# A change to a kernel

A Trainium2 kernel in raw Bass. Each change is traced through the code before it is run; then its result is given, and at the end why.

## The inputs

From the reference program:

~~~python
kernel_name = 'mk_sandwich_d2_jaxref_r8_7ec8b8'
~~~

The reference program's inputs, by name, type and shape:

~~~text
L0_attn_x: float32 [16, 256, 128]
L0_attn_in_proj_w: float32 [128, 512]
L0_attn_conv_w: float32 [256, 4]
L0_attn_conv_b: float32 [256]
L0_attn_x_proj_w: float32 [256, 40]
L0_attn_dt_proj_w: float32 [8, 256]
L0_attn_dt_proj_b: float32 [256]
L0_attn_A_log: float32 [256, 16]
L0_attn_D_param: float32 [256]
L0_attn_out_proj_w: float32 [256, 128]
L0_ffn_wq: float32 [128, 128]
L0_ffn_bq: float32 [128]
L0_ffn_wk: float32 [128, 128]
L0_ffn_bk: float32 [128]
L0_ffn_wv: float32 [128, 128]
L0_ffn_bv: float32 [128]
L0_ffn_wo: float32 [128, 128]
L0_ffn_bo: float32 [128]
L0_ffn_ln1_g: float32 [128]
L0_ffn_ln1_b: float32 [128]
L0_ffn_ln2_g: float32 [128]
L0_ffn_ln2_b: float32 [128]
L0_ffn_wr: float32 [128, 8]
L0_ffn_w1: float32 [8, 128, 512]
L0_ffn_b1: float32 [8, 512]
L0_ffn_w2: float32 [8, 512, 128]
L0_ffn_b2: float32 [8, 128]
L1_attn_W_qkv: float32 [128, 384]
L1_attn_b_qkv: float32 [384]
L1_attn_W_out: float32 [128, 128]
L1_attn_b_out: float32 [128]
L1_ffn_wqkv: float32 [2, 128, 1536]
L1_ffn_q_scale: float32 [2, 64]
L1_ffn_k_scale: float32 [2, 64]
L1_ffn_wo: float32 [2, 512, 128]
L1_ffn_ln_g: float32 [2, 128]
L1_ffn_ln_b: float32 [2, 128]
L1_ffn_w1: float32 [2, 128, 682]
L1_ffn_b1: float32 [2, 682]
L1_ffn_w2: float32 [2, 341, 128]
L1_ffn_b2: float32 [2, 128]
~~~

## The kernel

This version passes the check below. Parts that the changes do not touch are left out, as marked.

~~~python
from contextlib import ExitStack
import numpy as np
import concourse.bass as bass
from concourse import mybir
F32 = mybir.dt.float32
BF16 = mybir.dt.bfloat16
I32, U32 = mybir.dt.int32, mybir.dt.uint32
ALU = mybir.AluOpType
ACT = mybir.ActivationFunctionType
AX = mybir.AxisListType
P = 128
NB, T, C = 16, 256, 128
NTOK = NB * T
EPS = 1e-5
# ... lines 15 to 18 left out
def at_least(eng, sem, value):
    if not isinstance(value, int) or value > 0:
        eng.wait_ge(sem, value)
class Steps:
    def __init__(self, eng, sem, per=0):
        self.eng, self.sem, self.per, self.n, self.base = eng, sem, per, 0, 0
    def turn(self, t):
        assert self.n in (0, self.per), f"{self.n} steps in a turn, {self.per} stated"
        self.base, self.n = t * self.per, 0
# ... lines 28 to 38 left out
    def sb(self, name, shape, dt=F32):
        return self.ctx.enter_context(self.nc.sbuf_tensor(f"{self.tag}_{name}", shape, dt))
    def ps(self, name, shape=(P, 512), dt=F32):
        return self.ctx.enter_context(self.nc.psum_tensor(f"{self.tag}_ps_{name}", list(shape), dt))
    def sem(self, name):
        self.sems.append(self.signals.enter_context(self.nc.semaphore(f"{self.tag}_{name}")))
        return self.sems[-1]
# ... lines 46 to 52 left out
    for sem in sems:
# ... lines 54 to 163 left out
def phase_mamba(nc, w, after, signals, x_dram, x1_dram, slot_dram, y_dram, rows_dram):
    NG, GT, NCH, SQ = 8, 512, 4, 2
# ... lines 166 to 169 left out
    with ExitStack() as ctx:
# ... lines 171 to 175 left out
        conv_b = m.sb("conv_b", [P, H])
        xp_w = m.sb("xp_w", [P, H, 104])
        dt_w = m.sb("dt_w", [P, 256])
        dt_b = m.sb("dt_b", [P, H])
        a_neg = m.sb("a_neg", [P, H, NS])
        d_col = m.sb("d_col", [P, H])
        d_diag = m.sb("d_diag", [P, H, P])
        out_w = m.sb("out_w", [P, H, C])
        sel = m.sb("sel", [96, 32, P], BF16)
        mhalf = m.sb("mhalf", [P, NG * NCH])
        xt = m.sb("xt", [P, NG, NCH, C])
        void = m.sb("void", [P, FILL, ROW])
        stat = m.sb("stat", [P, NG * NCH, 6])
        mv = m.sb("mv", [P, NG * NCH, 2])
        ve, rstd, nmean, shift_in = (m.sb(n, [P, NG * NCH]) for n in ("ve", "rstd", "nmean", "shift_in"))
        xn = m.sb("xn", [P, NCH, C])
        xnT = m.sb("xnT", [P, SQ, T + KC - 1])
        u = [m.sb(f"u{i}", [P, H, GT]) for i in range(2)]
        gz = [m.sb(f"gz{i}", [P, H, GT]) for i in range(2)]
        dt = [m.sb(f"dt{i}", [P, H, SQ, T]) for i in range(2)]
        dtu = [m.sb(f"dtu{i}", [P, H, GT]) for i in range(2)]
        raw = m.sb("raw", [P, GT])
        bc = [m.sb(f"bc{i}", [96, GT], BF16) for i in range(2)]
        rest = m.sb("rest", [96, GT])
        mid = m.sb("mid", [96, GT], BF16)
        rest2 = m.sb("rest2", [96, GT])
        e_abs = m.sb("e_abs", [P, H, GT])
        above = m.sb("above", [P, H, GT])
        lnp = m.sb("lnp", [P, H, GT])
        brow = [m.sb(f"brow{i}", [P, 2, GT]) for i in range(RING)]
        bu = [m.sb(f"bu{i}", [P, H, GT]) for i in range(4)]
        hs = [m.sb(f"hs{i}", [P, H, GT]) for i in range(4)]
        prod = [m.sb(f"prod{i}", [P, H, GT]) for i in range(3)]
        yg = m.sb("yg", [P, H, GT])
        osb = m.sb("osb", [P, NCH, C])
        ostat = m.sb("ostat", [P, NCH, 6])
        omv = m.sb("omv", [P, NCH, 2])
# ... lines 213 to 218 stand in the diff
        y_ps = m.ps("y_ps", (P, H, GT))
        c_ps, pr = m.ps("c_ps"), m.ps("pr")
        w_in, id_in, conv_in = m.sem("w_in"), m.sem("id_in"), m.sem("conv_in")
        conv_rd, mhalf_rd = m.sem("conv_rd"), m.sem("mhalf_rd")
        x_in = [m.sem(f"x_in{i}") for i in range(2)]
        brow_in = [m.sem(f"brow_in{i}") for i in range(RING)]
        x1_out = after.x1_out
        pre_step, post_step, act_step = m.sem("pre_step"), m.sem("post_step"), m.sem("act_step")
        w_ready, a_exp = m.sem("w_ready"), m.sem("a_exp")
        var_ready, rstd_ready, xn_ready = m.sem("var_ready"), m.sem("rstd_ready"), m.sem("xn_ready")
        xT_ps, xT_sb, u_mm, u_sb, z_mm, z_sb = (m.sem(n) for n in ("xT_ps", "xT_sb", "u_mm", "u_sb", "z_mm", "z_sb"))
        bc_mm, raw_rd, rows_out = m.sem("bc_mm"), m.sem("raw_rd"), m.sem("rows_out")
        bc_hi, rest_rd, mid_rd, rest2_rd, bc_rd = (m.sem(n) for n in ("bc_hi", "rest_rd", "mid_rd", "rest2_rd", "bc_rd"))
        dt_mm, pos_rd, ln_sb, dt_rd, dtu_rd = (m.sem(n) for n in ("dt_mm", "pos_rd", "ln_sb", "dt_rd", "dtu_rd"))
        cc_mm, da_rd, bu_rd, scanned, prod_rd, y_acc = (m.sem(n) for n in ("cc_mm", "da_rd", "bu_rd", "scanned", "prod_rd", "y_acc"))
        skip_mm, yg_rd, out_mm, o_sb = m.sem("skip_mm"), m.sem("yg_rd"), m.sem("out_mm"), m.sem("o_sb")
# ... lines 235 to 240 stand in the diff
            def _(sp):
                lists = slot_dram.rearrange("(e q) n -> e q n", e=NE)
                yv = y_dram.rearrange("(i p r) n -> i p r n", p=P, r=FILL)
                def load(g, p):
                    at_least(sp, x_in[p], 8 * (g - p))
                    sp.dma_start(xt[:, g, :, :], xv[g]).then_inc(x_in[p], 16)
                def fill(i):
                    if i < NE * NFILL:
                        e, half = i // NFILL, i % NFILL
                        sv = lists[e][PIVOT - CAP:PIVOT + CAP].rearrange("(i p r) n -> i p r n", p=P, r=FILL)
                        sp.dma_start(sv[half], void[:, :, :]).then_inc(filled, 16)
                    else:
                        sp.dma_start(yv[i - NE * NFILL], void[:, :, 0:C]).then_inc(filled, 16)
                def keep_rows(g):
                    sp.wait_ge(raw_rd, g + 1)
                    at_least(sp, bu_rd, NS * (g - 1))
                    sp.dma_start(rows_dram[g % 2], raw[0:NS, :]).then_inc(rows_out, 16)
                def spread_rows(g, k):
                    i = NP * g + k
                    if k == 0:
                        sp.wait_ge(rows_out, 16 * (g + 1))
                    at_least(sp, bu_rd, 2 * (i - RING + 1))
                    sp.dma_start(brow[i % RING][:, :, :],
                                 rows_dram[g % 2][2 * k:2 * k + 2, :].partition_broadcast(P)).then_inc(brow_in[i % RING], 16)
                def store(g):
                    sp.wait_ge(on_rd, g + 1)
                    sp.dma_start(ov[g], xo[g]).then_inc(x1_out[g % 2], 16)
                sp.dma_start(xt[:, 0, :, :], xv[0]).then_inc(x_in[0], 16)
                sp.dma_start(ident[:, :], w["ident"]).then_inc(id_in, 16)
                sp.dma_start(in_w[:, :], w["L0_attn_in_proj_w"]).then_inc(conv_in, 16)
                sp.dma_start(convb[:, :, :].rearrange("p d k -> p (d k)"), w["conv_rep"]).then_inc(conv_in, 16)
                for dst, src in ((conv_b[:, :], w["conv_b_col"]),
                                 (xp_w[:, :, :], w["xp_w"]), (dt_w[96:104, :], w["L0_attn_dt_proj_w"]),
                                 (dt_b[:, :], w["dt_b_col"]), (a_neg[:, :, :], w["A_col"]),
                                 (d_col[:, :], w["D_col"]), (out_w[:, :, :], w["out_w"]),
                                 (sel[:, :, :], w["sel"])):
                    sp.dma_start(dst, src).then_inc(w_in, 16)
                for g in range(1, NG):
                    load(g, g % 2)
                sp.wait_ge(void_rd, 1)
                for g in range(NG):
                    keep_rows(g)
                    for k in range(NP):
                        spread_rows(g, k)
                        if g > 0 and k % 2 == 1:
                            fill(4 * (g - 1) + k // 2) if 4 * (g - 1) + k // 2 < NE * NFILL + NPAIR // (P * FILL) else None
                    if g == 0:
                        after.load(sp)
                    if g > 1:
                        store(g - 2)
                for g in range(NG - 2, NG):
                    store(g)
                sp.wait_ge(filled, 16 * (NE * NFILL + NPAIR // (P * FILL)))
            @block.gpsimd
            def _(pool):
                def pre_rstd(i, a, b):
                    ks = slice(a * NCH, b * NCH)
                    pool.wait_ge(var_ready, i + 1)
# ... lines 299 to 306 stand in the diff
                    nc.gpsimd.tensor_tensor(shift_out[:, :], onmean[:, :], orstd[:, :], ALU.mult).then_inc(orstd_ready, 1)
                def drive(g, p, s):
                    n = g * NS + s
                    i = NP * g + s // 2
                    if s == 0:
                        pool.wait_ge(dtu_rd, g + 1)
                    if s % 2 == 0:
                        pool.wait_ge(brow_in[i % RING], 16 * (i // RING + 1))
                    at_least(pool, scanned, n - 3)
                    b2 = brow[i % RING][:, s % 2, :].unsqueeze(1).to_broadcast([P, H, GT])
                    nc.gpsimd.tensor_tensor(bu[s % 4][:, :, :], dtu[p][:, :, :], b2, ALU.mult).then_inc(bu_rd, 1)
                def split(g, p):
                    pool.wait_ge(bc_hi, g + 1)
                    nc.gpsimd.tensor_tensor(rest[:, :], raw[0:96, :], bc[p][:, :], ALU.subtract).then_inc(rest_rd, 1)
                def split_low(g):
                    pool.wait_ge(mid_rd, g + 1)
                    at_least(pool, bc_rd, g)
                    nc.gpsimd.tensor_tensor(rest2[:, :], rest[:, :], mid[:, :], ALU.subtract).then_inc(rest2_rd, 1)
                def step_size(g, p):
                    pool.wait_ge(ln_sb, g + 1)
                    at_least(pool, da_rd, NS * (g - 1))
                    nc.gpsimd.tensor_tensor(dt[p][:, :, :, :].rearrange("p h q t -> p h (q t)"), above[:, :, :], lnp[:, :, :],
                                            ALU.add).then_inc(dt_rd, 2)
                def step_input(g, p):
                    pool.wait_ge(dt_rd, 2 * g + 2)
                    pool.wait_ge(u_sb, 2 * g + 2)
                    nc.gpsimd.tensor_tensor(dtu[p][:, :, :], dt[p][:, :, :, :].rearrange("p h q t -> p h (q t)"),
                                            u[p][:, :, :], ALU.mult).then_inc(dtu_rd, 1)
                def post_add(g):
                    pool.wait_ge(on_act, g + 1)
                    nc.gpsimd.tensor_tensor(xo[g], on[:, :, :], xt[:, g, :, :], ALU.add).then_inc(on_rd, 1)
                def body(g, p):
# ... lines 339 to 344 stand in the diff
                            post_add(g - 2)
                        if not last:
                            if s == 12:
                                split(g + 1, q)
                            if s == 14:
                                split_low(g + 1)
                            if s == 15:
# ... lines 352 to 357 stand in the diff
                                post_add(g - 1)
                pool.wait_ge(mhalf_rd, 1)
                pre_rstd(0, 0, 1)
                pre_rstd(1, 1, 2)
                pre_rstd(2, 2, NG)
                split(0, 0)
                split_low(0)
                for g in range(NG):
                    body(g, g % 2)
                post_rstd(NG - 1)
            @block.tensor
            def _(pe):
                def transposes(g):
                    pe.wait_ge(xn_ready, g + 1)
                    at_least(pe, o_sb, g - 2)
                    at_least(pe, z_sb, 2 * g)
                    for c in range(NCH):
                        last = pe.transpose(pr[:, c * P:(c + 1) * P], xn[:, c, :], ident[:, :])
                    last.then_inc(xT_ps, 1)
                def conv(g, j, taps, bank):
                    bank2 = bank.rearrange("p (q t) -> p q t", q=SQ)
                    if 0 in taps:
                        pe.wait_ge(xT_sb, g + 1)
                        if j == 1 and g > 0:
                            pe.wait_ge(u_sb, 2 * g + 1)
                    for k in taps:
                        last = pe.matmul(bank2, conv_w[:, k, j * P:(j + 1) * P], xnT[:, :, k:k + T],
                                         start=(k == 0), stop=(k == KC - 1))
                    if KC - 1 in taps:
                        last.then_inc(u_mm, 1)
                def gate_in(g, j, bank):
                    bank2 = bank.rearrange("p (q t) -> p q t", q=SQ)
                    if j == 0:
                        pe.wait_ge(pos_rd, 2 * g + 2)
                    elif g > 0:
                        pe.wait_ge(z_sb, 2 * g + 1)
                    pe.matmul(bank2, in_w[:, (j + 2) * P:(j + 3) * P], xnT[:, :, KC - 1:KC - 1 + T],
                              start=True, stop=True).then_inc(z_mm, 1)
                def project(g, p):
                    pe.wait_ge(u_sb, 2 * g + 2)
                    for h in range(H):
                        last = pe.matmul(pr[0:104, :], xp_w[:, h, :], u[p][:, h, :], start=(h == 0), stop=(h == 1))
# ... lines 400 to 425 left out
                def out_proj(g):
# ... lines 427 to 429 left out
                    at_least(pe, o_sb, g)
                    for c in range(NCH):
                        for h in range(H):
                            last = pe.matmul(pr[:, c * P:(c + 1) * P], yg[:, h, c * P:(c + 1) * P], out_w[:, h, :],
                                             start=(h == 0), stop=(h == 1))
                    last.then_inc(out_mm, 1)
                def body(g, p):
                    q = 1 - p
                    for i, s in enumerate(range(NS)):
# ... lines 439 to 443 left out
                        if g + 1 < NG:
                            if s == 0:
                                transposes(g + 1)
                            if s == 1:
                                conv(g + 1, 0, range(KC), pr[:, :])
                            if s == 3:
                                conv(g + 1, 1, (0, 1), pr[:, :])
                            if s == 4:
                                conv(g + 1, 1, (2, 3), pr[:, :])
                            if s == 5:
                                project(g + 1, q)
                            if s == 7:
                                step_size(g + 1, 0, pr[:, :])
                            if s == 8:
                                step_size(g + 1, 1, pr[:, :])
                            if s == 10:
                                gate_in(g + 1, 0, pr[:, :])
                            if s == 12:
                                gate_in(g + 1, 1, pr[:, :])
# ... lines 463 to 485 left out
            def _(act):
# ... lines 487 to 489 left out
                def pre_norm(g):
                    act.wait_ge(rstd_ready, min(g, 2) + 1)
                    at_least(act, xT_ps, g)
                    for c in range(NCH):
                        k = NCH * g + c
                        last = nc.scalar.activation(xn[:, c, :], xt[:, g, c, :], ACT.Identity,
                                                    bias=shift_in[:, k:k + 1], scale=rstd[:, k:k + 1])
                    last.then_inc(xn_ready, 1)
                def copy_xT(g):
                    act.wait_ge(xT_ps, g + 1)
                    at_least(act, z_mm, 2 * g)
                    nc.scalar.copy(xnT[:, :, KC - 1:], pr[:, :].rearrange("p (q t) -> p q t", q=SQ)).then_inc(xT_sb, 1)
                def silu(g, p, j, bank):
# ... lines 503 to 505 left out
                    nc.scalar.activation(u[p][:, j, :], bank, ACT.Silu, bias=conv_b[:, j:j + 1]).then_inc(u_sb, 1)
# ... lines 507 to 511 left out
                def keep_raw(g, p):
                    act.wait_ge(bc_mm, g + 1)
                    at_least(act, dt_mm, 2 * g)
                    at_least(act, rest_rd, g)
                    at_least(act, rows_out, 16 * g)
                    nc.scalar.copy(raw[0:104, :], pr[0:104, :]).then_inc(raw_rd, 1)
                def bc_high(g, p):
                    act.wait_ge(raw_rd, g + 1)
                    at_least(act, cc_mm, NS * (g - 1))
                    nc.scalar.copy(bc[p][:, :], raw[0:96, :]).then_inc(bc_hi, 1)
                def bc_mid(g, p):
                    act.wait_ge(rest_rd, g + 1)
                    nc.scalar.copy(mid[:, :], rest[:, :]).then_inc(mid_rd, 1)
                    nc.scalar.copy(bc[p][32:64, :], rest[32:64, :])
                def bc_low(g, p):
                    act.wait_ge(rest2_rd, g + 1)
                    nc.scalar.copy(bc[p][64:96, :], rest2[64:96, :]).then_inc(bc_rd, 1)
                def softplus_linear(g, h, bank):
                    if h == 0:
                        own.turn(g)
                    act.wait_ge(dt_mm, 2 * g + h + 1)
                    own.mark(nc.scalar.activation(e_abs[:, h, :], bank, ACT.Abs, bias=dt_b[:, h:h + 1]))
                    if h == 0:
                        at_least(act, dt_rd, 2 * g)
                    nc.scalar.activation(above[:, h, :], bank, ACT.Relu, bias=dt_b[:, h:h + 1]).then_inc(pos_rd, 1)
                def softplus_log(g):
                    own.settle()
                    own.mark(nc.scalar.activation(e_abs[:, :, :], e_abs[:, :, :], ACT.Exp, scale=-1.0))
                    own.settle()
                    nc.scalar.activation(lnp[:, :, :], e_abs[:, :, :], ACT.Ln, bias=1.0).then_inc(ln_sb, 1)
                def decay(g, p, s):
                    n = g * NS + s
                    if s == 0:
                        act.wait_ge(dt_rd, 2 * g + 2)
                    at_least(act, scanned, n - 1)
                    for h in range(H):
                        last = nc.scalar.activation(da[s % 2][:, h, :, 1:], dt[p][:, h, :, 1:], ACT.Exp,
                                                    scale=a_neg[:, h, s:s + 1])
                    last.then_inc(da_rd, 1)
# ... lines 551 to 557 stand in the diff
                    for c in range(NCH):
                        last = nc.scalar.activation(on[:, c, :], src[:, c * P:(c + 1) * P], ACT.Identity,
                                                    bias=shift_out[:, c:c + 1], scale=orstd[:, c:c + 1])
                    last.then_inc(on_act, 1)
                def body(g, p):
                    q = 1 - p
                    kept = osb[:, :, :].rearrange("p c n -> p (c n)")
                    for s in range(NS):
                        if s + AHEAD < NS:
# ... lines 567 to 573 stand in the diff
                                silu_gate(0, 0, 0, y_ps[:, 0, :])
                                silu_gate(0, 0, 1, y_ps[:, 1, :])
                                exp_and_log()
                            if s == 1:
                                copy_xT(g + 1)
                            if s == 4:
                                silu(g + 1, q, 0, pr[:, :])
                                exp_and_log()
                            if s == 5:
                                silu(g + 1, q, 1, pr[:, :])
                                exp_and_log()
                            if s == 6:
                                keep_raw(g + 1, q)
                            if s == 7:
                                bc_high(g + 1, q)
                            if s == 8:
                                softplus_linear(g + 1, 0, pr[:, :])
                            if s == 9:
                                bc_mid(g + 1, q)
                                softplus_linear(g + 1, 1, pr[:, :])
                            if s == 10:
                                softplus_log(g + 1)
                            if s == 11:
                                silu_gate(g + 1, q, 0, pr[:, :])
                                exp_and_log()
                            if s == 12:
                                bc_low(g + 1, q)
                            if s == 13:
                                silu_gate(g + 1, q, 1, pr[:, :])
                                exp_and_log()
                            if s == 14 and g + 2 < NG:
                                pre_norm(g + 2)
                            if s == 15 and g > 0:
                                copy_out(g - 1)
# ... lines 608 to 614 stand in the diff
                act.wait_ge(w_in, 16 * NW)
                nc.scalar.activation(a_neg[:, :, :], a_neg[:, :, :], ACT.Exp).then_inc(a_exp, 1)
                silu(0, 0, 0, y_ps[:, 0, :])
                pre_norm(1)
                silu(0, 0, 1, y_ps[:, 1, :])
                exp_and_log()
                keep_raw(0, 0)
                bc_high(0, 0)
                for h in range(H):
                    softplus_linear(0, h, y_ps[:, h, :])
                softplus_log(0)
                bc_mid(0, 0)
                act.wait_ge(w_ready, 1)
                decay(0, 0, 0)
                bc_low(0, 0)
                decay(0, 0, 1)
                for g in range(NG):
                    body(g, g % 2)
                post_norm(NG - 1, pr)
            @block.vector
            def _(dve):
                pre_own = Steps(dve, pre_step)
                post_own = Steps(dve, post_step, per=2 * NCH)
                dve.memset(mhalf[:, :], -0.5).then_inc(mhalf_rd, 1)
                dve.memset(xnT[:, :, 0:KC - 1], 0.0)
                for i in range(2):
                    dve.memset(da[i][:, :, :, 0:1], 0.0)
                def weights():
                    dve.wait_ge(conv_in, 32)
                    for k in range(KC):
                        ins = dve.tensor_tensor(conv_w[:, k, :], in_w[:, 0:256], convb[:, :, k], ALU.mult)
                    ins.then_inc(conv_rd, 1)
                    dve.wait_ge(id_in, 16)
                    dve.wait_ge(w_in, 16 * NW)
                    for h in range(H):
                        dve.tensor_scalar(d_diag[:, h, :], ident[:, :], d_col[:, h:h + 1], None, ALU.mult)
                    dve.wait_ge(a_exp, 1)
                    dve.tensor_scalar(a_neg[:, :, :], a_neg[:, :, :], -1.0, None, ALU.mult).then_inc(w_ready, 1)
# ... lines 653 to 655 left out
                def pre_stats(a, b):
                    ks = slice(a * NCH, b * NCH)
                    for g in range(a, b):
                        dve.wait_ge(x_in[g % 2], 16 * (g // 2 + 1))
                        for c in range(NCH):
                            pre_own.mark(dve.bn_stats(stat[:, NCH * g + c, :], xt[:, g, c, :]))
                    pre_own.settle(apart=True)
                    for k in range(a * NCH, b * NCH):
                        pre_own.mark(dve.bn_aggr(mv[:, k, :], stat[:, k, :]))
                    pre_own.settle()
                    dve.tensor_scalar(nmean[:, ks], mv[:, ks, 0], -1.0, None, ALU.mult)
                    dve.tensor_scalar(ve[:, ks], mv[:, ks, 1], EPS, None, ALU.add).then_inc(var_ready, 1)
                def step_size(g, p):
                    dve.wait_ge(ln_sb, g + 1)
                    at_least(dve, da_rd, NS * (g - 1))
                    at_least(dve, dtu_rd, g - 1)
                    dve.tensor_tensor(dt[p][:, :, :, :].rearrange("p h q t -> p h (q t)"), above[:, :, :], lnp[:, :, :],
                                      ALU.add).then_inc(dt_rd, 2)
                def step_input(g, p):
                    dve.wait_ge(dt_rd, 2 * g + 2)
                    dve.tensor_tensor(dtu[p][:, :, :], dt[p][:, :, :, :].rearrange("p h q t -> p h (q t)"),
                                      u[p][:, :, :], ALU.mult).then_inc(dtu_rd, 1)
                def scan(g, p, s):
                    n = g * NS + s
                    dve.wait_ge(da_rd, n + 1)
                    dve.wait_ge(bu_rd, n + 1)
                    at_least(dve, prod_rd, n - 3)
                    dve.tensor_tensor_scan(hs[s % 4][:, :, :].rearrange("p h t -> p (h t)"),
                                           da[s % 2][:, :, :, :].rearrange("p h q t -> p (h q t)"),
                                           bu[s % 4][:, :, :].rearrange("p h t -> p (h t)"), 0.0, ALU.mult, ALU.add).then_inc(scanned, 1)
                def times_c(g, s):
                    n, d = g * NS + s, NS * g + s
                    dve.wait_ge(cc_mm, d + 1)
                    dve.wait_ge(scanned, n + 1)
                    at_least(dve, y_acc, d - 2)
                    c2 = c_ps[:, :].unsqueeze(1).to_broadcast([P, H, GT])
                    dve.tensor_tensor(prod[d % 3][:, :, :], hs[s % 4][:, :, :], c2, ALU.mult).then_inc(prod_rd, 1)
                def gate(g, p):
                    dve.wait_ge(y_acc, NS * (g + 1))
# ... lines 695 to 702 stand in the diff
                    for c in range(NCH):
                        post_own.mark(dve.bn_aggr(omv[:, c, :], ostat[:, c, :]))
                    post_own.settle()
                    at_least(dve, orstd_ready, g)
                    dve.tensor_scalar(onmean[:, :], omv[:, :, 0], -1.0, None, ALU.mult)
                    dve.tensor_scalar(ove[:, :], omv[:, :, 1], EPS, None, ALU.add).then_inc(ovar_ready, 1)
                def post_add(g):
# ... lines 710 to 716 stand in the diff
                            gate(g - 1, 1 - p)
                        if s > 0:
# ... lines 719 to 728 stand in the diff
                weights()
                pre_stats(1, 2)
                pre_stats(2, NG)
                step_size(0, 0)
                step_input(0, 0)
                for g in range(NG):
                    body(g, g % 2)
                gate(NG - 1, 1)
                post_stats(NG - 1, pr)
                post_add(NG - 1)
    return m.sems
class Resident:
    def __init__(self, nc, ctx, signals, late_signals, w):
        m = Arena(nc, ctx, "aw", signals)
        self.arrived = m.sem("arrived")
        self.x1_out, self.xa_out = ([m.sem(f"{n}{i}") for i in range(2)] for n in ("x1_out", "xa_out"))
        self.placed = [nc.alloc_semaphore(f"placed{i}") for i in range(2)]
        self.ys_out = [nc.alloc_semaphore(f"ys_out{i}") for i in range(3)]
        self.sems = m.sems + self.placed + self.ys_out
        late = Arena(nc, ctx, "late", late_signals)
        self.win_arrived, self.x2_out = late.sem("win_arrived"), late.sem("x2_out")
        self.win_in = [late.sem(f"win_in{i}") for i in range(3)]
        self.late_sems = late.sems
        self.xn = m.sb("xn", [P, NTOK // P, C])
        self.best, self.which, self.row = (m.sb(n, [P, NTOK // P, k]) for n, k in (("best", NE), ("which", 2), ("row", 2)))
        self.begin, self.begin_i = m.sb("begin", [P, NE]), m.sb("begin_i", [P, NE], I32)
        self.sources = []
        def tile(name, shape, source):
            self.sources.append((m.sb(name, shape), w[source]))
            return self.sources[-1][0]
        self.ident = tile("ident", [P, P], "ident")
        self.wq, self.wk = tile("wq", [P, P], "wq_by_row"), tile("wk", [P, P], "wk_by_row")
        self.bq, self.bk = tile("bq", [P, 1], "bq_col"), tile("bk", [P, 1], "bk_col")
        self.wv, self.wo = tile("wv", [P, C], "L0_ffn_wv"), tile("wo", [P, C], "L0_ffn_wo")
        self.bv, self.bo = tile("bv", [P, C], "bv_row"), tile("bo", [P, C], "bo_row")
        self.wr = tile("wr", [P, 8], "L0_ffn_wr")
        self.g1, self.b1 = tile("g1", [P, 1], "ln1_g_col"), tile("b1", [P, 1], "ln1_b_col")
# ... lines 766 to 795 left out
def phase_attention(nc, t, experts, old, signals, w, xa_dram, qk_dram, slot_dram):
    NH, HD, G, J, HP = 16, 8, 4, 4, 32
    NCH = T // P
    LEAD = 6
    MBANK = (1, 1, 1, 0)
    with ExitStack() as ctx:
# ... lines 802 to 832 left out
        mask, before, place = (m.sb(n, [P, NCH, 2, NE]) for n in ("mask", "before", "place"))
# ... lines 834 to 858 left out
        with nc.Block() as block:
# ... lines 860 to 1126 left out
            def _(act):
                act.wait_ge(w_ready, 1)
                def ln_affine(b):
                    act.wait_ge(hT_mm, b + 1)
                    at_least(act, v_mm, b)
                    nc.scalar.activation(hT[:, :], flat[0][:, 0:T], ACT.Identity, bias=b1[:, 0:1],
                                         scale=g1[:, 0:1]).then_inc(hT_sb, 1)
                def qk_bias(b, p):
                    act.wait_ge(qk_mm, b + 1)
                    at_least(act, bounced[p], 16 * (b // 2))
                    nc.scalar.activation(qk[p][:, 0, :], flat[0][:, 0:T], ACT.Identity, bias=bq[:, 0:1])
                    nc.scalar.activation(qk[p][:, 1, :], flat[0][:, T:2 * T], ACT.Identity, bias=bk[:, 0:1]).then_inc(qk_sb, 1)
# ... lines 1139 to 1142 left out
                def heads_out(b):
                    act.wait_ge(pv_mm, 8 * (b + 1))
                    at_least(act, oq_mm, b)
                    for h in range(2):
                        nc.scalar.copy(oT[:, 2 * h:2 * h + 2, :], o_ps[:, 2 * h:2 * h + 2, :]).then_inc(oT_sb, 1)
                def out_copy(b):
                    act.wait_ge(o2_mm, b + 1)
                    at_least(act, wo_mm, b)
                    nc.scalar.copy(oT2[:, :], flat[0][:, 0:T]).then_inc(o2_sb, 1)
                def h2_affine(b):
                    act.wait_ge(h2_mm, b + 1)
                    at_least(act, lg_mm, b)
                    nc.scalar.activation(h2T[:, :], flat[1][:, 0:T], ACT.Identity, bias=b2[:, 0:1],
# ... lines 1156 to 1180 left out
            def _(dve):
# ... lines 1182 to 1199 left out
                def stats(b):
                    ln.turn(b)
# ... lines 1202 to 1207 left out
                    dve.tensor_scalar(ve[:, :], mv[:, :, 1], EPS, None, ALU.add).then_inc(var_rd, 1)
                def norm_once(b):
# ... lines 1210 to 1214 left out
                    dve.tensor_scalar(ve2[:, :], ve2[:, :], EPS, None, ALU.add).then_inc(var2_rd, 1)
# ... lines 1216 to 1251 left out
                def normalise(b):
                    dve.wait_ge(oq_mm, b + 1)
                    out.turn(b)
# ... lines 1255 to 1271 left out
                def out_stats(b, p):
# ... lines 1273 to 1280 left out
                    dve.tensor_scalar(ve3[:, :], mv2[:, :, 1], EPS, None, ALU.add).then_inc(var3_rd, 1)
# ... lines 1282 to 1292 left out
                def pivots(b, src=count):
                    places.turn(b)
# ... lines 1295 to 1303 left out
                def pick_two(b):
                    tops.turn(b)
# ... lines 1306 to 1415 left out
def phase_experts(nc, t, weights, old, signals, x1_dram, xa_dram, slot_dram, y_dram, x2_dram):
    FD, NF = 512, 4
    NG, GT, NCH = 8, 512, 4
# ... lines 1419 to 1425 left out
    with ExitStack() as ctx:
# ... lines 1427 to 1459 left out
        with nc.Block() as block:
# ... lines 1461 to 1553 left out
            def _(act):
                act.wait_ge(arrived, loaded)
                def affine(n):
                    act.wait_ge(in_mm, n + 1)
                    at_least(act, h_mm, NF * (n - 1))
                    nc.scalar.activation(hg[n % 2][:, :], in_ps[:, :], ACT.Identity, bias=ln_b[:, 0:1],
                                         scale=ln_g[:, 0:1]).then_inc(hg_sb, 1)
                def relu(n, f):
# ... lines 1562 to 1564 left out
                    nc.scalar.activation(hr[n % 2][:, f, :], h_ps[f][:, :], ACT.Relu,
                                         bias=b1[:, n // 2, f:f + 1]).then_inc(relu_rd, 1)
# ... lines 1567 to 1580 left out
                def normalise(g):
                    act.wait_ge(shift_rd, g + 1)
                    for c in range(NCH):
                        ins = nc.scalar.activation(yy[:, g, 1, c, :], yy[:, g, 0, c, :], ACT.Identity,
                                                   bias=shift[g % 2][:, c:c + 1], scale=rstd[g % 2][:, c:c + 1])
# ... lines 1586 to 1594 left out
            def _(dve):
# ... lines 1596 to 1633 left out
                def bias(n):
# ... lines 1635 to 1647 left out
                for n in range(NT):
                    way_back(n)
                    bias(n)
# ... lines 1651 to 1659 left out
                def add_up(g):
                    sums.turn(g)
# ... lines 1662 to 1669 left out
                def stats(g):
                    ln.turn(g)
# ... lines 1672 to 1679 left out
                    dve.tensor_scalar(ve[g % 2][:, :], mv[g % 2][:, :, 1], EPS, None, ALU.add).then_inc(var_rd, 1)
                def turn(g):
                    dve.wait_ge(rstd_rd, g + 1)
                    at_least(dve, rn_rd, g - 1)
                    dve.scalar_tensor_tensor(shift[g % 2][:, :], mv[g % 2][:, :, 0], -1.0, rstd[g % 2][:, :], ALU.mult,
                                             ALU.mult).then_inc(shift_rd, 1)
# ... lines 1686 to 1690 left out
                for g in range(NG):
# ... lines 1692 to 1694 left out
                    turn(g)
# ... lines 1696 to 1699 left out
WIN, HOP, NWIN = 32, 16, 8
WTOK = HOP * (NWIN - 1) + WIN
def phase_windows(nc, resident, old, signals, x2_dram, x3_dram, r_dram, t):
    NT, TAIL, HD = 18, WTOK - P, 8
    NG, SQ, NCH = NB // 2, 2, 4
    xv, ov, rv = (d.rearrange("(g p c) n -> g p c n", c=NCH, p=P) for d in (x2_dram, x3_dram, r_dram))
    with ExitStack() as ctx:
# ... lines 1707 to 1722 left out
        on, oT = m.sb("on", [P, SQ * NWIN, WIN]), [m.sb(f"oT{i}", [P, 4, SQ * NWIN, HD]) for i in range(2)]
# ... lines 1724 to 1741 left out
        ri_rd, on_rd, oT_rd, y_mm, y_rd = (m.sem(n) for n in ("ri_rd", "on_rd", "oT_rd", "y_mm", "y_rd"))
# ... lines 1743 to 1748 left out
        with nc.Block() as block:
# ... lines 1750 to 1793 left out
            def _(pe):
# ... lines 1795 to 1830 left out
                def weigh(g):
                    pe.wait_ge(aT_rd, g + 1)
                    at_least(pe, on_rd, g)
# ... lines 1834 to 1876 left out
            def _(act):
                def copy_x(k):
                    for i, tiles in enumerate(banks(k)):
                        act.wait_ge(xT_mm, 2 * k + i + 1)
                        tail, first = tiles[0] >= NB, 1 if tiles[0] >= NB else 0
                        if tail:
                            z = tiles[0] - NB
                            nc.scalar.copy(xT[:, 8 * z:8 * z + 8, P:WTOK], t_ps[i][:, 0:P].rearrange("p (b t) -> p b t", t=TAIL))
                        ins = nc.scalar.copy(xT[:, tiles[first]:tiles[-1] + 1, 0:P],
                                             t_ps[i][:, first * P:len(tiles) * P].rearrange("p (b t) -> p b t", t=P))
                        ins.then_inc(xT_sb, 1)
                def copy_v(n):
                    b0, b1 = 3 * n, min(3 * n + 3, NB)
                    act.wait_ge(v_mm, n + 1)
                    nc.scalar.activation(vT[:, b0:b1, :].rearrange("p b t -> p (b t)"), (o_ps, y_ps)[n % 2][:, 0:(b1 - b0) * WTOK],
                                         ACT.Identity, bias=bv[:, 0:1]).then_inc(v_sb, 1)
                def normalise(dst, src, scale, shift, n):
                    for c in range(n):
                        ins = nc.scalar.activation(dst[c], src[c], ACT.Identity, bias=shift[:, c:c + 1], scale=scale[:, c:c + 1])
# ... lines 1896 to 1928 left out
            def _(dve):
# ... lines 1930 to 1938 left out
                def norm(k):
# ... lines 1940 to 1949 left out
                    dve.tensor_scalar(ve[:, :], mv[:, :, 1], EPS, None, ALU.add).then_inc(var_rd, 1)
                def bias(b):
# ... lines 1952 to 1964 left out
                def turn(g):
                    dve.wait_ge(ex_rd, g + 1)
                    at_least(dve, pv_mm, g)
                    dve.transpose(aT[:, :, :], at[:, :, :]).then_inc(aT_rd, 1)
                    at_least(dve, on_rd, g)
                    dve.tensor_reduce(rs[:, :], at[:, :, :], AX.X, ALU.add).then_inc(rs_rd, 1)
                    dve.wait_ge(rs_rd, g + 1)
                    dve.reciprocal(ri[:, :, :, :], rs[:, :].rearrange("p (i s l) -> p s i l", i=4, s=SQ)).then_inc(ri_rd, 1)
                def divide(g):
# ... lines 1974 to 1976 left out
                    dve.tensor_tensor(on[:, :, :], o_ps[:, :].rearrange("p (k t) -> p k t", t=WIN),
                                      ri[:, :, :, :].rearrange("p s i l -> p (s i l)").unsqueeze(2).to_broadcast([P, SQ * NWIN, WIN]),
                                      ALU.mult).then_inc(on_rd, 1)
                    dve.wait_ge(on_rd, g + 1)
                    at_least(dve, y_mm, g - 1)
                    dve.transpose(oT[g % 2][:, :, :, :].rearrange("p h k d -> p k h d"), on[:, :, :]).then_inc(oT_rd, 1)
                def stats(g, src, st, mean, less, dst, done, used):
# ... lines 1984 to 1991 left out
                    dve.tensor_scalar(dst[:, :], mean[:, :, 1], EPS, None, ALU.add).then_inc(done, 1)
# ... lines 1993 to 2004 left out
                for b in range(NB):
                    bias(b)
                dve.wait_ge(resident.x2_out, 16 * NG)
                shift(0)
                for g in range(NG + 2):
                    if g < NG:
                        turn(g)
# ... lines 2012 to 2066 left out
        for sem, dst, src in ((self.r_in[g % 2], self.r, r_dram), (self.x3_in, self.x3, x3_dram)):
            rows_ = src[4 * g * P:4 * (g + 1) * P, :].rearrange("(b c p) n -> p b c n", c=2, p=P)
            sp.dma_start(dst[:, 2 * g:2 * g + 2, :, :], rows_).then_inc(sem, 16)
def phase_local(nc, t, old, r_dram, x3_dram, out_dram):
    NH, HD, NP, NCH = 8, 64, 4, 2
    INNER = NH * HD
    U, Q, K = NCH * NP, 0, 1
    NG, FC, GT, NF, HC = 8, 4, 512, 3, C // 2
# ... lines 2075 to 2078 left out
    with ExitStack() as ctx:
# ... lines 2080 to 2107 left out
        on = m.sb("on", [P, FC, C])
# ... lines 2109 to 2127 left out
        with nc.Block() as block:
# ... lines 2129 to 2417 left out
            def _(act):
                def shift(n, b):
# ... lines 2420 to 2423 left out
                    nc.scalar.copy(hT[0:HD, 0:T], a_ps[0:HD, 0:T]).then_inc(l.hT_sb, 1)
                    nc.scalar.copy(hT[HD:P, 1:T + 1], a_ps[HD:P, 0:T]).then_inc(l.hT_sb, 1)
                def square(n, b, c, x):
# ... lines 2427 to 2429 left out
                    nc.scalar.activation(sq[x][:, :, :].rearrange("p h d -> p (h d)"), qk_ps[:, x, :],
                                         ACT.Square).then_inc(l.sq_rd[x], 1)
                def v_copy(n, b, c):
                    l = at[n]
                    act.wait_ge(l.v_mm, NCH * b + c + 1)
                    nc.scalar.copy(v[b % 4][:, c, :], a_ps[:, :]).then_inc(l.v_sb, 1)
                def q_copy(n, b, c):
# ... lines 2437 to 2440 left out
                    nc.scalar.copy(qT[b % 2][:, :, c * P:(c + 1) * P],
                                   qk_ps[:, Q, :].rearrange("p (j t) -> p j t", j=NP)).then_inc(l.xT_sb[Q], 1)
                def k_copy(n, b, c):
# ... lines 2444 to 2447 left out
                    for h in range(2):
                        rows_ = slice(h * HD, (h + 1) * HD)
                        nc.scalar.copy(kT[b % 2][rows_, h, :, c * P:(c + 1) * P],
                                       qk_ps[rows_, K, :].rearrange("p (j t) -> p j t", j=NP)).then_inc(l.xT_sb[K], 1)
                def exps(n, b, u):
# ... lines 2453 to 2457 left out
                    for h in range(2):
                        head = 2 * j + h
                        nc.scalar.activation(pe_[u % 2][:, h, 0:nk], s_ps[u % 2][:, h * 192:h * 192 + nk], ACT.Exp,
                                             bias=nbias[:, u % 2, h:h + 1], scale=qs[b % 2][:, c, head:head + 1],
                                             accum_out=rs[:, u % 2, h:h + 1]).then_inc(l.ex_rd, 1)
                def p_copy(n, b, u):
# ... lines 2464 to 2468 left out
                    nc.scalar.copy(pT[u % 2][:, 0:k, :], t_ps[u % 2][:, 0:k * P].rearrange("p (h t) -> p h t", h=k)).then_inc(l.pT_sb, 1)
                def o_copy(n, b, c):
# ... lines 2471 to 2473 left out
                    nc.scalar.copy(oT[c][:, :, :], o_ps[:, :].rearrange("p (j t) -> p j t", j=NP)).then_inc(l.oT_sb, 1)
# ... lines 2475 to 2502 left out
                def affine(n, g):
# ... lines 2504 to 2506 left out
                    nc.scalar.activation(fT[g % 2][:, :], ft_ps[:, :], ACT.Identity, bias=t.lb[n][:, 0:1],
                                         scale=t.lg[n][:, 0:1]).then_inc(f.fT_sb, 1)
                def gelu(n, g, i):
# ... lines 2510 to 2512 left out
                    nc.scalar.activation(gl[p][:, i, :], h_ps[(p + i) % 2][:, :], ACT.Gelu,
                                         bias=t.b1[n][:, NF + i:NF + i + 1]).then_inc(f.gl_rd, 1)
# ... lines 2515 to 2552 left out
            def _(dve):
# ... lines 2554 to 2638 left out
                def norm_stats(n, g):
                    f, ln = ff[n], lns[n]
                    ln.turn(g)
# ... lines 2642 to 2648 left out
                    dve.tensor_scalar(ve[:, :], mv[:, :, 1], EPS, None, ALU.add).then_inc(f.var_rd, 1)
# ... lines 2650 to 2663 left out
                def finish(n, g):
# ... lines 2665 to 2672 left out
                    end.turn(g)
# ... lines 2674 to 2681 left out
                    dve.tensor_scalar(ve2[:, :], mv2[:, :, 1], EPS, None, ALU.add).then_inc(var2_rd, 1)
                    dve.wait_ge(rstd2_rd, g + 1)
                    for c in range(FC):
                        ins = dve.tensor_scalar(on[:, c, :], rn[:, c, :], mv2[:, c, 0:1], rstd2[:, c:c + 1], ALU.subtract, ALU.mult)
# ... lines 2686 to 2688 left out
                    dve.tensor_tensor(ro[p][:, :, :], on[:, :, :], group(t.x3, g), ALU.add).then_inc(f.ro_rd, 1)
# ... lines 2690 to 2743 left out
def build_program(nc, w, out):
# ... lines 2745 to 2750 left out
    kept, *stages = (ExitStack() for _ in range(5))
    with ExitStack() as ctx:
        resident = Resident(nc, ctx, kept, stages[3], w)
        old = phase_mamba(nc, w, resident, stages[0], w["L0_attn_x"].rearrange("b t c -> (b t) c"), x1, slots, ys,
                          state_rows)
        with ExitStack() as part:
            experts = ExpertWeights(nc, part, kept, w)
# ... lines 2758 to 2764 left out
        kept.close()
# ... lines 2766 to 2784 left out
~~~

## The check

Each version is built for the chip and then run in the instruction-level simulator with its race detector on. The run must end, and the outputs must be finite and agree with the reference within bounds. A version can fail by a data race, a semaphore race, a deadlock, NaN or inf, wrong values, a read of memory that it has not written, or a refusal by the build. The simulator fills memory that was never written with NaN and refuses most reads of bytes that still belong to an earlier tile. The race detector takes semaphore waits and drains, with what follows from them, as order. Queue order serves between TensorE's matmuls and transposes, except in the row-tile case below; on another engine it does not order a compute instruction's write after an earlier compute instruction's read, whatever the distance. It also counts as data races, when nothing orders them, two engines on one PSUM bank and 32-partition quadrant, reads included; two matmuls from different row tiles of one tiling mode into one bank and quadrant; and two Pool instructions in which different Q7 cores both read or both write the same 16 partitions, the cores being counted from each operand's start partition. A wait on an engine's compute instruction covers its earlier compute instructions. Most reads of SBUF or PSUM bytes last written under another tensor's name are refused, padding included.

## Change 1, to the kernel above

~~~diff
--- before.py
+++ after.py
@@ -213,6 +213,7 @@
         ove = m.sb("ove", [P, NCH])
         orstd = m.sb("orstd", [P, NCH])
         onmean, shift_out = m.sb("onmean", [P, NCH]), m.sb("shift_out", [P, NCH])
+        osum, osq = m.sb("osum", [P, NCH]), m.sb("osq", [P, NCH])
         on = m.sb("on", [P, NCH, C])
         xo = [after.xn[:, NCH * g:NCH * (g + 1), :] for g in range(NG)]
         da = [m.ps(f"da{i}", (P, H, SQ, T)) for i in range(2)]
@@ -235,6 +236,7 @@
         ovar_ready, orstd_ready, on_act, on_rd = (m.sem(n) for n in ("ovar_ready", "orstd_ready", "on_act", "on_rd"))
         void_rd, filled = m.sem("void_rd"), m.sem("filled")
         in_rstd, out_rstd = m.sem("in_rstd"), m.sem("out_rstd")
+        omean_rd, osq_rd, ove_rd = m.sem("omean_rd"), m.sem("osq_rd"), m.sem("ove_rd")
         NW = 8
         with nc.Block() as block:
             @block.sync
@@ -299,8 +301,18 @@
                     nc.gpsimd.tensor_tensor(rstd[:, ks], ve[:, ks], mhalf[:, ks], ALU.pow).then_inc(in_rstd, 1)
                     pool.wait_ge(in_rstd, i + 1)
                     nc.gpsimd.tensor_tensor(shift_in[:, ks], nmean[:, ks], rstd[:, ks], ALU.mult).then_inc(rstd_ready, 1)
+                def post_mean(g):
+                    pool.wait_ge(o_sb, g + 1)
+                    at_least(pool, orstd_ready, g)
+                    nc.gpsimd.tensor_scalar(onmean[:, :], osum[:, :], -1.0 / C, None, ALU.mult).then_inc(omean_rd, 1)
                 def post_rstd(g):
-                    pool.wait_ge(ovar_ready, g + 1)
+                    if g < NG - 1:
+                        pool.wait_ge(osq_rd, g + 1)
+                        at_least(pool, out_rstd, g)
+                        nc.gpsimd.tensor_scalar(ove[:, :], osq[:, :], 1.0 / C, EPS, ALU.mult, ALU.add).then_inc(ove_rd, 1)
+                        pool.wait_ge(ove_rd, g + 1)
+                    else:
+                        pool.wait_ge(ovar_ready, 1)
                     at_least(pool, on_act, g)
                     nc.gpsimd.tensor_tensor(orstd[:, :], ove[:, :], mhalf[:, 0:NCH], ALU.pow).then_inc(out_rstd, 1)
                     pool.wait_ge(out_rstd, g + 1)
@@ -339,6 +351,8 @@
                     q, last = 1 - p, g + 1 == NG
                     for s in range(NS):
                         drive(g, p, s)
+                        if g > 1 and s == 0:
+                            post_mean(g - 2)
                         if g > 1 and s == 4:
                             post_rstd(g - 2)
                         if g > 1 and s == 8:
@@ -352,6 +366,8 @@
                                 step_size(g + 1, q)
                                 step_input(g + 1, q)
                         else:
+                            if s == 6:
+                                post_mean(g - 1)
                             if s == 10:
                                 post_rstd(g - 1)
                             if s == 15:
@@ -551,7 +567,19 @@
                 def copy_out(g):
                     act.wait_ge(out_mm, g + 1)
                     at_least(act, on_act, g)
-                    nc.scalar.copy(osb[:, :, :].rearrange("p c n -> p (c n)"), pr[:, :]).then_inc(o_sb, 1)
+                    at_least(act, omean_rd, g)
+                    for c in range(NCH):
+                        last = nc.scalar.activation(osb[:, c, :], pr[:, c * P:(c + 1) * P], ACT.Identity,
+                                                    accum_out=osum[:, c:c + 1])
+                    last.then_inc(o_sb, 1)
+                def post_squares(g):
+                    act.wait_ge(omean_rd, g + 1)
+                    at_least(act, ove_rd, g)
+                    at_least(act, on_rd, g)
+                    for c in range(NCH):
+                        last = nc.scalar.activation(on[:, c, :], osb[:, c, :], ACT.Square, bias=onmean[:, c:c + 1],
+                                                    accum_out=osq[:, c:c + 1])
+                    last.then_inc(osq_rd, 1)
                 def post_norm(g, src):
                     act.wait_ge(orstd_ready, g + 1)
                     at_least(act, on_rd, g)
@@ -567,7 +595,9 @@
                             decay(g, p, s + AHEAD)
                         elif g + 1 < NG:
                             decay(g + 1, q, s + AHEAD - NS)
-                        if s == 3 and g > 1:
+                        if s == 2 and g > 1:
+                            post_squares(g - 2)
+                        if s == 6 and g > 1:
                             post_norm(g - 2, kept)
                         if g + 1 < NG:
                             if s == 0 and g == 0:
@@ -608,7 +638,9 @@
                         else:
                             if s == 3:
                                 copy_out(g - 1)
-                            if s == 9:
+                            if s == 8:
+                                post_squares(g - 1)
+                            if s == 12:
                                 post_norm(g - 1, kept)
                 pre_norm(0)
                 copy_xT(0)
@@ -695,8 +727,7 @@
                     at_least(dve, out_mm, g)
                     dve.tensor_tensor(yg[:, :, :], y_ps[:, :, :], gz[p][:, :, :], ALU.mult).then_inc(yg_rd, 1)
                 def post_stats(g, src):
-                    post_own.turn(g)
-                    dve.wait_ge(o_sb if g < NG - 1 else out_mm, g + 1)
+                    dve.wait_ge(out_mm, g + 1)
                     for c in range(NCH):
                         post_own.mark(dve.bn_stats(ostat[:, c, :], src[:, c * P:(c + 1) * P]))
                     post_own.settle(apart=True)
@@ -710,7 +741,6 @@
                     dve.wait_ge(on_act, g + 1)
                     dve.tensor_tensor(xo[g], on[:, :, :], xt[:, g, :, :], ALU.add).then_inc(on_rd, 1)
                 def body(g, p):
-                    kept = osb[:, :, :].rearrange("p c n -> p (c n)")
                     for s in range(NS):
                         scan(g, p, s)
                         if s == 1 and g > 0:
@@ -719,10 +749,6 @@
                             times_c(g, s - 1)
                         elif s == 0 and g > 0:
                             times_c(g - 1, NS - 1)
-                        if s == 1 and g > 1:
-                            post_stats(g - 2, kept)
-                        if g + 1 == NG and s == 5:
-                            post_stats(g - 1, kept)
                     if g == NG - 1:
                         times_c(g, NS - 1)
                 pre_stats(0, 1)
~~~

### Trace

1. The diff, hunk by hunk.
 - SBUF: adds `osum`, `osq`, each [P, 4] fp32.
 - Semaphores: adds `omean_rd`, `osq_rd`, `ove_rd`.
 - Pool: new `post_mean` writes `onmean` from `osum`. `post_rstd` now computes `ove` from `osq` for g < 7, and waits `ovar_ready` 1 for g = 7.
 - Pool body: `post_mean(g - 2)` at s = 0; in the last turn `post_mean(g - 1)` at s = 6.
 - ACT `copy_out`: four Identity activations with `accum_out=osum`, plus a wait on `omean_rd`. New `post_squares` writes `on` and `osq`.
 - ACT body: `post_squares(g - 2)` at s = 2; `post_norm(g - 2)` moves from s = 3 to s = 6. In the last turn, `post_squares(g - 1)` at s = 8 and `post_norm(g - 1)` from s = 9 to s = 12.
 - DVE: `post_stats` loses `post_own.turn` and the `o_sb` choice; its calls inside the body go, leaving `post_stats(NG - 1, pr)`.

2. Space and operands. The two tiles hold 32 bytes of data per partition, so the growth is small. `post_mean` and the `ove` step on Pool touch only SBUF, which suits an engine without PSUM access. `copy_out` reads `pr` on ScalarE, and ScalarE may read PSUM. `accum_out=rs[:, u % 2, h:h + 1]` in `exps` is the same operand form.

3. Is `osum` safe between turns? It is written by `copy_out(g)`, whose last activation increments `o_sb`; `post_mean(g)` waits `o_sb` g+1 before reading. The next overwrite is behind `at_least(act, omean_rd, g)`, which is the previous read. The pair is ordered both ways.

4. Is `onmean` overwritten while still read? Readers of turn g-1 are `post_squares(g-1)` as bias and the Pool multiply into `shift_out`. `post_mean(g)` waits `orstd_ready` g. That increment sits on the multiply, and the same `post_rstd(g-1)` had waited `osq_rd` g, so both readers are behind it. For g = 7 the DVE writes `onmean` after `at_least(dve, orstd_ready, g)`, that is 7, reached by `post_rstd(6)`.

5. `osq`, `ove` and `on`. `post_squares(g)` waits `ove_rd` g, the previous read of `osq`, and `on_rd` g, the previous read of `on`. `post_norm(g)` rewrites `on` after `orstd_ready` g+1, which follows `osq_rd` g+1. In `post_rstd`, `ove` is rewritten after `out_rstd` g, its earlier reader, and is read after `pool.wait_ge(ove_rd, g + 1)`. No unordered pair here.

6. DVE tail. With the body calls gone, `post_stats(7)` is the only user of `post_own`, whose base and count start at 0, so dropping `turn` leaves the step values 1 to 8. `ovar_ready` gets exactly one increment, matching `wait_ge(ovar_ready, 1)`. `wait_ge(out_mm, 8)` is what the old code picked for g = 7.

7. Turn order, a middle trip, g = 4.
 - Pool s = 0: `drive(4,0)`, then `post_mean(2)` waits `o_sb` 3. That comes from ACT `copy_out(2)` in body(3) at s = 15 (`if s == 15 and g > 0`).
 - The printed initial decays (0 and 1) point to `AHEAD` = 2, though its definition is left out. The ACT step before the copy would then be `decay(4,1)`, needing `scanned` 64, which needs `bu` through index 63, driven in Pool body(3). No cycle shows.
 - ACT s = 2: `post_squares(2)` waits `omean_rd` 3, `ove_rd` 2 and `on_rd` 2, the last two from Pool body(3) at s = 4 and s = 8.
 - Pool s = 4: `post_rstd(2)` waits `osq_rd` 3. ACT s = 6: `post_norm(2)` raises `on_act` to 3. Pool s = 8: `post_add(2)` waits `on_act` 3.
 - ACT s = 15: `copy_out(3)` waits `on_act` 3, already reached at s = 6 of the same body. The middle trip runs.

8. First trips. Body(1) s = 15: `copy_out(0)` waits `on_act` 0 and `omean_rd` 0, both skipped by `at_least`. Body(2): `post_squares(0)` waits `omean_rd` 1; `post_norm(0)` at s = 6 raises `on_act` to 1. Then `copy_out(1)` at s = 15 waits `on_act` 1, which is met.

9. Last trip, g = 7. Here `g + 1 < NG` is false, so the `else` arm runs `copy_out(g - 1)` at s = 3. Is its wait met there? `copy_out(6)` contains `act.wait_ge(out_mm, 7)` and `at_least(act, on_act, g)`, with g = 6, so `on_act` must be 6.
 - `on_act` is incremented by `last.then_inc(on_act, 1)` in `post_norm`, once per call, on ACT itself.
 - Calls up to body(6): `post_norm(0)` in body(2) through `post_norm(4)` in body(6), five in all, so `on_act` = 5.
 - The sixth is `post_norm(5)` in body(7). Before the diff it stood under `if s == 3 and g > 1`, ahead of the `else` arm in the same trip, so it preceded the copy. Now it stands under `if s == 6 and g > 1`.
 - ACT at s = 3 of body(7) therefore waits for an increment that its own queue issues three trips later. The Trainium skill describes ScalarE's queue as strict FIFO, so the later activation cannot overtake the wait.

10. Can anything else raise `on_act`? Every printed other use is a wait: `post_rstd`, `post_add` on Pool, `post_add` on DVE, `copy_out`. The wait also guards real data: `osb` still holds turn 5 until `post_norm(5)` reads it, so it is no spare condition.

11. Spread of the stop. With ACT held, Pool `post_rstd(5)` at s = 4 completes, since `post_squares(5)` ran at s = 2. Pool s = 6 `post_mean(6)` then waits `o_sb` 7, which `copy_out(6)` never gives. Decays also cease, so scans cease, and nothing from another engine releases ACT.

12. Weighing. The new buffers show ordered pairs in steps 3 to 5, and no race shows in turns 0 to 6. The moved `post_norm` against the unmoved last-turn `copy_out` is a self-wait on ACT, certain on every schedule. The forecast is a hang in the last turn.

Verdict before the run: it deadlocks (chance of passing: 3 in 100).

### Result

The version deadlocked.

~~~text
DeadlockException: Deadlock detected!
simulate(): machine quiescent with 5 timeline(s) still parked — deadlock:
  Core 0: ACT waits for an instruction of its own.
  Core 0: ACT is stuck at I-2763 (EventSemaphore, just before kernel.py:572): m_on_act (Sem165) is 5 and must be >= 6. ACT I-2782 (Activation, kernel.py:587) would add 1, but comes 15 instructions after this wait, on the same engine; 2 more instructions would add to it.
  Core 0: SP is stuck at I-284 (DMACopy, kernel.py:265): m_bu_rd (Sem155) is 119 and must be >= 120. PL I-766 (TensorTensor, kernel.py:329) would add 1, but comes 2 instructions after I-763, where PL is stuck; 8 more instructions would add to it.
  Core 0: PL is stuck at I-763 (EventSemaphore, just before kernel.py:307): m_o_sb (Sem162) is 6 and must be >= 7. ACT I-2767 (Activation, kernel.py:572) would add 1, but comes 4 instructions after I-2763, where ACT is stuck.
  Core 0: DVE is stuck at I-3889 (EventSemaphore, just before kernel.py:715): m_da_rd (Sem154) is 118 and must be >= 119. ACT I-2770 (Activation, kernel.py:564) would add 1, but comes 6 instructions after I-2763, where ACT is stuck; 9 more instructions would add to it.
  Core 0: PE is stuck at I-1852 (EventSemaphore, just before kernel.py:429): m_prod_rd (Sem157) is 117 and must be >= 118. DVE I-3894 (TensorTensor, kernel.py:724) would add 1, but comes 3 instructions after I-3889, where DVE is stuck; 10 more instructions would add to it.
~~~

## Trying a fix

Step 9 found this: ACT's wait at I-2763 sees `m_on_act` at 5 and needs 6, which I-2782, 15 instructions later, would supply. The last `copy_out(g - 1)` must follow `post_norm(g - 2, kept)`; moving the copy to s = 6 keeps the new timing of the norm.

~~~diff
--- before.py
+++ after.py
@@ -637,5 +637,5 @@
                                 copy_out(g - 1)
                         else:
-                            if s == 3:
+                            if s == 6:
                                 copy_out(g - 1)
                             if s == 8:
~~~

At s = 6 ACT issues `post_norm(5)` before `copy_out(6)`, so `on_act` reaches 6. Pool's `post_mean(6)` stands behind `drive(7, 6)`, which feeds the scan that ACT's decay of index 120 needs, so no new cycle shows. `post_squares(6)` at s = 8 gets `on_rd` 6 from Pool's `post_add(5)`, itself behind its drive. The risk left is a tail fault that the hang hid, above all in unprinted lines; the recounted waits make that unlikely. Chance of passing: 90 in 100.

The patched version passed the check.

The run confirms that the whole schedule ends with correct values and no race reported once the last `copy_out(6)` stands at s = 6; it was not run on a chip. The patch cures the fault by order and keeps every part of the change. It gives up only the earlier place of that copy, which Pool's `post_mean(6)` now awaits in the same trip. The forecast's decay index 120 rests on `AHEAD` = 2, a left-out line.

## Why change 1 failed

A wait that only a later instruction of its own in-order queue can satisfy never ends. That the queue is strict FIFO comes from the Trainium skill; the rest is the code's own order. Before the change, `if s == 3 and g > 1` put `post_norm(g - 2, kept)` ahead of the `else` arm in the same trip, and that order let the copy's wait on `on_act` be met; the wait itself protects `osb`. A chip would hang too.

The trace in hindsight. The forecast of a hang was right. Step 9 decided it, and steps 10 and 11 hold: nothing else raises `on_act`, and Pool is parked on `o_sb` 7 with `bu_rd` at 119, that is after `drive(7, 6)`. Step 6 rested on left-out lines of `Steps` for its step values, and step 7 took `AHEAD` = 2. The failing run supports that value: `da_rd` 118 is 112 plus the decays through index 5, issued by s = 3. The failing run never reached `post_norm(5)`, nor the orderings of steps 3 to 5 for the tail of turns 6 and 7; the patched version ran through them and passed.

To carry over. When a block that signals a semaphore moves to a later trip of an unrolled schedule, check every arm, the last turn's separate one included, for a wait on that semaphore that now stands ahead of the signal on the same engine, or on another engine that the signal itself depends on, and recount the increments issued ahead of it.
